# A change to a kernel

A Trainium2 kernel in raw Bass. Each change is traced through the code before it is run; then its result is given, and at the end why.

## The inputs

From the reference program:

~~~python
kernel_name = 'mk_decoder_preln_d1_seqx_r8_1b7959'
~~~

The reference program's inputs, by name, type and shape:

~~~text
x: float32 [128, 64, 128]
ctx_1024: float32 [128, 64, 128]
L0_attn_wq: float32 [128, 128]
L0_attn_bq: float32 [128]
L0_attn_wk: float32 [128, 128]
L0_attn_bk: float32 [128]
L0_attn_wv: float32 [128, 128]
L0_attn_bv: float32 [128]
L0_attn_wo: float32 [128, 128]
L0_attn_bo: float32 [128]
L0_xattn_Wq: float32 [128, 128]
L0_xattn_bq: float32 [128]
L0_xattn_Wk: float32 [128, 128]
L0_xattn_bk: float32 [128]
L0_xattn_Wv: float32 [128, 128]
L0_xattn_bv: float32 [128]
L0_xattn_Wo: float32 [128, 128]
L0_xattn_bo: float32 [128]
L0_ffn_norm_scale: float32 [128]
L0_ffn_w_router: float32 [8, 128]
L0_ffn_w_up: float32 [8, 512, 128]
L0_ffn_w_down: float32 [8, 128, 256]
~~~

## The kernel

This version passes the check below. Parts that the changes do not touch are left out, as marked.

~~~python
from contextlib import ExitStack
import math
import concourse.bass as bass
from concourse import mybir
F32, BF16 = mybir.dt.float32, mybir.dt.bfloat16
I32, U32 = mybir.dt.int32, mybir.dt.uint32
ALU = mybir.AluOpType
ACT = mybir.ActivationFunctionType
AX = mybir.AxisListType
P = 128
B, L, E, H = 128, 64, 128, 16
D = E // H
D1 = D + 1
T = B * L
NT = T // P
GT = 4
NG = NT // GT
GW = GT * P
NE, HID, TOPK = 8, 256, 2
LAGS = 5
NPAIR = NE * (NE - 1) // 2
NPW = 32
NXI = NPAIR
# ... lines 24 to 30 left out
DEST, EXPERT, GATE, SLOPE, MEAN = E, E + 1, E + 3, E + 5, E + 6
# ... lines 32 to 36 left out
RANKED = [8, 11, 14, 17, 18, 19]
STORED = [9, 10, 11, 12, 13]
NB = len(BATCHES)
# ... lines 40 to 45 stand in the diff
OCT = P // (B - EARLY_B)
PITCH = L * (2 * L + 1)
HEADS = [(0, 6), (6, 11), (11, 16)]
def need(eng, sem, count):
    if not (isinstance(count, int) and count <= 0):
        eng.wait_ge(sem, count)
def bcast_rows(ap, rows, width):
    return bass.AP(ap.tensor, 0, [[0, rows], [1, width]])
def build(nc, x, ctx_t, ctx_r, wqkv_p, b_all, wo, wq2, wk2, wv2t, wo2, bq2, bk2, bv2, scale, w_router, w_up, w_down,
          tri, stri, ident, iota, dest, walk, place, late_in, out):
    with ExitStack() as ctx:
        def sb(name, shape, dt=F32):
            return ctx.enter_context(nc.sbuf_tensor(name, shape, dt))
        def sem(name):
            return ctx.enter_context(nc.semaphore(name))
        def sems(name, n):
            return [sem(f"{name}{i}") for i in range(n)]
# ... lines 63 to 67 left out
        wo_s, wq2_s, wk2_s, wv2t_s, wo2_s = (sb(n, [P, E]) for n in ("wo_s", "wq2_s", "wk2_s", "wv2t_s", "wo2_s"))
        bq2_s, bk2_s, bv2_s, scale_s = sb("bq2_s", [P, 1]), sb("bk2_s", [P, 1]), sb("bv2_s", [P, 1]), sb("scale_s", [P, 1])
        wvo_s, bv2_wide = sb("wvo_s", [P, E]), sb("bv2_wide", [P, P])
        wr_s = sb("wr_s", [P, NE])
# ... lines 72 to 78 left out
        tri_s, stri_s, id_s = sb("tri_s", [P, P]), sb("stri_s", [P, P]), sb("id_s", [P, P])
        iota_s = sb("iota_s", [P, 162])
        row_of, tile_of_row, row_weight = (iota_s[:, 159 + j:160 + j] for j in range(3))
        iota2 = sb("iota2", [P, P, 2], BF16)
        tile2 = sb("tile2", [P, NT], BF16)
# ... lines 84 to 89 left out
        dest_s = sb("dest_s", [P, NT], U32)
        ones_f = sb("ones_f", [P, P])
        stri_b, ones_b = sb("stri_b", [P, P], BF16), sb("ones_b", [P, P], BF16)
        ones3 = sb("ones3", [P, P], BF16)
# ... lines 94 to 96 left out
        vo_f, vo_r, vo_a, vo_b = (sb(f"vo_{n}", [3, E]) for n in ("f", "r", "a", "b"))
        vo_p = [sb(f"vo_p{i}", [3, E], BF16) for i in range(3)]
        vo3 = sb("vo3", [P, E], BF16)
# ... lines 100 to 108 left out
        qk = [sb(f"qk{i}", [P, GT, 2 * E]) for i in range(2)]
# ... lines 110 to 117 left out
        oT = sb("oT", [P, GW])
# ... lines 119 to 122 left out
        x2T, q2T, k2T = sb("x2T", [P, GW]), sb("q2T", [P, GW]), sb("k2T", [P, GW])
        ct = [sb(f"ct{i}", [P, GW]) for i in range(2)]
        gd = [sb(f"gd{i}", [P, GT, 2, L]) for i in range(2)]
        mean, mean_early, mean_late = (sb(n, [P, L]) for n in ("mean", "mean_early", "mean_late"))
        top8, top_at, top_f = sb("top8", [P, 8]), sb("top_at", [P, 8], U32), sb("top_f", [P, 8])
# ... lines 128 to 130 left out
        circ = [sb(f"circ{i}", [P, GT, P]) for i in range(2)]
        u = [sb(f"u{i}", [P, GT, E]) for i in range(2)]
        st_e, mv_e = sb("st_e", [P, GT, 6]), sb("mv_e", [P, NT, 2])
        vv_e, rs_e = sb("vv_e", [P, 2, NT]), sb("rs_e", [P, 2, NT])
# ... lines 135 to 140 stand in the diff
        gap, gap_e, gap_s = (sb(n, [P, NT]) for n in ("gap", "gap_e", "gap_s"))
        used = [sb(f"used{i}", [P, NPAIR]) for i in range(2)]
        rank = sb("rank", [P, NT])
# ... lines 144 to 152 left out
        select = sb("select", [P, NT + NXI])
        row_u = sb("row_u", [P, NT + NXI], U32)
# ... lines 155 to 162 left out
        class Selection:
            def __init__(self, p):
                def tile(at, width):
                    first_col = (p * (7 * NE + 2 * NPAIR) + at) * MAXB
# ... lines 167 to 170 left out
                self.pos, self.mine = tile(7 * NE, NPAIR), tile(7 * NE + NPAIR, NPAIR)
# ... lines 172 to 192 left out
        hidT = ct
        eq, gt = [sb(f"eq{i}", [P, 2, TOPK]) for i in range(2)], [sb(f"gt{i}", [P, 2]) for i in range(2)]
        bank = [ctx.enter_context(nc.psum_tensor(f"bank{i}", [P, 512], F32)) for i in range(8)]
        settled = sem("settled")
# ... lines 197 to 203 stand in the diff
        a_ex = sem("a_ex")
        a_mr, a_nb, c_mr, c_nb = sem("a_mr"), sem("a_nb"), sem("c_mr"), sem("c_nb")
        a_tr, a_xT, a_proj, a_pev, a_f, a_outer = (sem(n) for n in ("a_tr", "a_xT", "a_proj", "a_pev", "a_f", "a_outer"))
        b_run, b_mul, b_red = sem("b_run"), sem("b_mul"), sem("b_red")
        c_den, c_on, c_tr, c_oT, c_y, c_x1, c_st, c_mv, c_ve, c_rs = (
            sem(n) for n in ("c_den", "c_on", "c_tr", "c_oT", "c_y", "c_x1", "c_st", "c_mv", "c_ve", "c_rs"))
        d_xh, d_tr, d_xT, d_k, d_kT, d_q, d_qT, d_gram, d_gd = (
            sem(n) for n in ("d_xh", "d_tr", "d_xT", "d_k", "d_kT", "d_q", "d_qT", "d_gram", "d_gd"))
        gram_out = sems("gram_out", 2)
        diag_in, mean_ch, mean_mm, prob_e = sem("diag_in"), sem("mean_ch"), sem("mean_mm"), sem("prob_e")
        prob_out, circ_0, circ_in = sem("prob_out"), sem("circ_0"), sems("circ_in", 2)
        fold_wide, fold_mm, fold_w, fold_ch = (sem(n) for n in ("fold_wide", "fold_mm", "fold_w", "fold_ch"))
        e_v, e_u, e_y, e_x2, e_st, e_mv, e_ve, e_rs = (
            sem(n) for n in ("e_v", "e_u", "e_y", "e_x2", "e_st", "e_mv", "e_ve", "e_rs"))
        e_root, e_nb, e_vr, e_ms = sem("e_root"), sem("e_nb"), sem("e_vr"), sem("e_ms")
        f_xr, f_tr, f_xT, f_sc = (sem(n) for n in ("f_xr", "f_tr", "f_xT", "f_sc"))
        f_sel = sems("f_sel", 2)
        s_exp, s_cnt, s_pos, s_used, s_mine, s_slot, s_go = (
            sem(n) for n in ("s_exp", "s_cnt", "s_pos", "s_used", "s_mine", "s_slot", "s_go"))
        s_gate, s_ready = sem("s_gate"), sem("s_ready")
        xs_out = sem("xs_out")
        early_0 = sem("early_0")
        cleared, made, w_scaled = sem("cleared"), sem("made"), sem("w_scaled")
        o_low, o_tile, o_part, o_whole, o_mm = (sem(n) for n in ("o_low", "o_tile", "o_part", "o_whole", "o_mm"))
        e_mr, e_s = sem("e_mr"), sem("e_s")
        r_ch, r_mm, r_idx = sem("r_ch"), sem("r_mm"), sem("r_idx")
        x_tr, x_xT, x_up, x_silu, x_h, x_ht, x_hT, x_dn, x_xl, x_y = (
            sem(n) for n in ("x_tr", "x_xT", "x_up", "x_silu", "x_h", "x_ht", "x_hT", "x_dn", "x_xl", "x_y"))
        x_eq, x_gt, x_z, x_acc = sem("x_eq"), sem("x_gt"), sem("x_z"), sem("x_acc")
# ... lines 233 to 235 left out
        b_o2 = bias3[:, 4 * E:5 * E]
        b_vo = vo3[:].unsqueeze(1).broadcast_to([P, GT, E])
        def settle(eng):
            eng.sem_inc(settled, 1)
        def grp(n, i=None):
            if i is None:
                return n, n % 2, n // 2
            return 2 * i + n, n % 2, i + n // 2
# ... lines 244 to 282 left out
        dyn = bass.ds
        block = ctx.enter_context(nc.Block())
        @block.sync
        def _(sp):
# ... lines 287 to 293 left out
            for dst, src in ((id_s[:], ident), (bias_f, bcast_rows(b_all, 3, NBIAS)), (wqkv[:], wqkv_p)):
                sp.dma_start(dst, src).then_inc(const_in, 16)
            for dst, src in ((wo_s[:], wo), (wq2_s[:], wq2), (wk2_s[:], wk2), (wv2t_s[:], wv2t),
# ... lines 297 to 300 left out
                sp.dma_start(dst, src).then_inc(w_in, 16)
                n_w += 16
            assert n_w == N_W
            with sp.Fori(1, NG // 2) as i:
                x_load(i)
            for k in range(2):
                sp.dma_start(ct[k][:], ctx_t[:, k * GW:(k + 1) * GW]).then_inc(ct_in[k], 16)
            def gram_store(g, p, r):
                sp.wait_ge(d_gd, g + 1)
                settle(sp)
                need(sp, gram_out[p], 16 * r)
                sp.dma_start(bass.AP(gram_d.tensor, g * (GT * P * 2 * L), [[2 * L, P], [P * 2 * L, GT], [1, 2 * L]]),
                             gd[p][:].rearrange("p t a b -> p t (a b)")).then_inc(gram_out[p], 16)
            def gram_and_context(i):
                for k in range(2):
                    g, p, r = grp(k, i)
                    gram_store(g, p, r)
                    sp.wait_ge(d_k, g + 1)
                    sp.dma_start(ct[p][:], ctx_t[:, bass.ds((g + 2) * GW, GW)]).then_inc(ct_in[p], 16)
            def diagonals(first, last):
                for k in range(2):
                    sp.wait_ge(gram_out[k], 16 * last // 2)
                a, n = first * 2 * GT, (last - first) * 2 * GT
                sp.dma_start(diag[a:a + n], bass.AP(gram_d.tensor, a * L * 2 * L, [[L * 2 * L, n], [2 * L + 1, L], [1, L]])
                             ).then_inc(diag_in, 16)
            for first, last in DIAG_PARTS:
                if first == 0:
                    gram_and_context(0)
# ... lines 329 to 335 stand in the diff
                    sp.dma_start(bass.AP(gram_t.tensor, first_b * PITCH, [[2 * L, L], [2 * PITCH, GT], [1, 2 * L]]),
                                 gd[g % 2][h * L:(h + 1) * L].rearrange("p t a b -> p t (a b)")).then_inc(gram_out[g % 2], 16)
            for k in range(2):
# ... lines 339 to 353 stand in the diff
            sp.wait_ge(prob_out, 16)
# ... lines 355 to 360 stand in the diff
                sp.wait_ge(f_xr, t + GT)
                sp.wait_ge(e_ms, 2 * b + 2)
                sp.wait_ge(s_gate, 2 * b + 3)
# ... lines 364 to 375 stand in the diff
                    row_store(STORED.index(g))
            for g in range(len(STORED), NG):
                row_store(g)
        @block.gpsimd
        def _(pool):
            pool.memset(mean_early[:], 0.0).then_inc(early_0, 1)
            pool.memset(bias3[:], 0.0).then_inc(padded, 1)
            pool.memset(vo3[:], 0.0).then_inc(padded, 1)
            pool.memset(ones3[:], 1.0).then_inc(setup, 1)
            pool.memset(power[:], -0.5).then_inc(setup, 1)
            for k in range(2):
                pool.memset(v9[k][:], 1.0).then_inc(setup, 1)
            pool.memset(ones_f[:], 1.0).then_inc(setup, 1)
# ... lines 389 to 392 left out
            pool.wait_ge(setup, 5)
            def rstd(g, p, stats, seen, ve, ve_sem, rs, rs_sem, mr, mr_sem, nb, nb_sem, normed):
# ... lines 395 to 397 left out
                nc.gpsimd.tensor_scalar(ve[:], stats[p][:, :, 1], 1.0, LN_EPS, ALU.mult, ALU.add).then_inc(ve_sem, 1)
# ... lines 399 to 407 left out
            def outer_product(g, p, r, k):
# ... lines 409 to 412 left out
                nc.gpsimd.tensor_tensor(qk[p][:, k, :], ex[k % 2][:], rl[k % 2][:], ALU.add).then_inc(a_f, 1)
# ... lines 414 to 417 left out
                nc.gpsimd.tensor_tensor(
                    outer[k], v9[k % 2][:].unsqueeze(3).broadcast_to([P, H, D1, D]),
                    kk.unsqueeze(2).broadcast_to([P, H, D1, D]), ALU.mult).then_inc(a_outer, 1)
# ... lines 421 to 436 left out
            def cross_slot(n):
                e = cross_stage(n, 0)
                if e:
                    g, p, r = e
                    own = slice(GT * g, GT * g + GT)
# ... lines 442 to 449 left out
                    nc.gpsimd.tensor_tensor(mr_e[:, own], mv_e[:, own, 0], rs_e[:, 0, own], ALU.mult).then_inc(e_mr, 1)
                    pool.wait_ge(e_mr, g + 1)
                    nc.gpsimd.tensor_scalar(nb_e[:, own], mr_e[:, own], -1.0, None, ALU.mult).then_inc(e_nb, 1)
# ... lines 453 to 470 left out
            pool.wait_ge(xs_out, 16 * NG)
# ... lines 472 to 484 left out
        def _(act):
            def a_evac_xT(g, p, r):
                act.wait_ge(a_tr, g + 1)
                need(act, a_proj, GT * g)
                nc.scalar.activation(xT[:], bank[0][:], ACT.Copy).then_inc(a_xT, 1)
            def a_evac_proj(g, p, r, k):
# ... lines 491 to 496 left out
                nc.scalar.activation(v9[k % 2][:, :, 0:D], bank[1][:, 2 * E:3 * E].rearrange("p (h d) -> p h d", h=H),
                                     ACT.Copy).then_inc(a_pev, 1)
                act.wait_ge(a_pev, 3 * t + 1)
                nc.scalar.activation(ex[k % 2][:], ex[k % 2][:], ACT.Exp, scale=-1.0).then_inc(a_ex, 1)
            def norm(g, p, rs, nb, nb_sem, dst, dst_sem):
                act.wait_ge(nb_sem, g + 1)
                for k in range(GT):
                    nc.scalar.activation(dst[:, k, :], X[:, bass.ds(GT * g + k, 1), :].rearrange("p a b -> p (a b)"),
# ... lines 505 to 510 stand in the diff
                    a_evac_proj(*a1, 0)
                if d:
# ... lines 513 to 515 left out
                if c:
                    act.wait_ge(c_tr, c[0] + 1)
                    need(act, c_y, c[0])
                    nc.scalar.activation(oT[:], bank[5][:], ACT.Copy).then_inc(c_oT, 1)
                if a1:
                    a_evac_proj(*a1, 1)
                if d:
                    act.wait_ge(d_k, d[0] + 1)
# ... lines 524 to 527 left out
                    nc.scalar.activation(x2T[:], bank[5][:], ACT.Copy).then_inc(d_xT, 1)
# ... lines 529 to 539 left out
                if d:
                    g, p, r = d
                    act.wait_ge(d_gram, g + 1)
                    need(act, gram_out[p], 16 * r)
# ... lines 544 to 560 stand in the diff
                    need(act, f_sc, g)
                    nc.scalar.activation(xrT[:], bank[3][:], ACT.Copy).then_inc(f_xT, 1)
                if m:
                    g, p, r = m
                    act.wait_ge(e_nb, g + 1)
                    for t in range(GT * g, GT * g + GT):
                        nc.scalar.activation(xs[:, t, 0:E], X[:, t, :], ACT.Identity, bias=nb_e[:, t:t + 1],
# ... lines 568 to 571 left out
                    nc.scalar.activation(X[:, GT * g:GT * g + GT, :].rearrange("p t e -> p (t e)"),
                                         zero[:, 0:1].broadcast_to([P, GW]), ACT.Copy).then_inc(cleared, 1)
# ... lines 574 to 576 left out
                if n == NG + 3:
                    act.wait_ge(w_in, N_W + 16 * NE)
                    nc.scalar.activation(w_up_s, w_up_s, ACT.Copy, scale=scale_s[:, 0:1]).then_inc(w_scaled, 1)
            cross_slots(cross_slot)
            for b in range(NT // NSORT):
                act.wait_ge(o_tile, b + 1)
                need(act, o_mm, b - 1)
                nc.scalar.activation(is_row[b % 2][:, :, 0], is_tile[b % 2], ACT.Copy, scale=row_of).then_inc(o_part, 1)
            def expert_slot(n, i):
                xt, up, ht = (expert_stage(n, i, k) for k in (2, 1, 0))
                if xt:
# ... lines 588 to 592 left out
                    nc.scalar.activation(xgT[p][:, 0:wide], bank[0][:, 0:wide], ACT.Copy).then_inc(x_xT, 1)
# ... lines 594 to 599 left out
                if ht:
# ... lines 601 to 604 left out
                    nc.scalar.activation(hidT[p][:], bank[5][:], ACT.Copy).then_inc(x_hT, 1)
# ... lines 606 to 611 left out
        def _(dve):
            def split_biases():
                dve.wait_ge(const_in, 48)
                n = 0
                def step(ins):
                    nonlocal n
                    n += 1
                    ins.then_inc(bias_ch, 1)
                    dve.wait_ge(bias_ch, n)
# ... lines 621 to 627 left out
                dve.wait_ge(padded, 2)
# ... lines 629 to 647 left out
            def times_q(g, p, r, k):
                t = GT * g + k
                need(dve, b_red, t)
                for c, (lo, hi) in enumerate(HEADS):
                    n_h = hi - lo
                    dve.wait_ge(b_run, 3 * t + c + 1)
                    qq = qk[p][:, k, lo * D:hi * D].rearrange("p (h d) -> p h d", h=n_h)
                    nc.vector.tensor_tensor(
                        R[:, lo:hi], bank[2 + c][:, 0:n_h * D1 * D].rearrange("p (h e d) -> p h e d", h=n_h, e=D1),
                        qq.unsqueeze(2).broadcast_to([P, n_h, D1, D]), ALU.mult).then_inc(b_mul, 1)
                dve.wait_ge(b_mul, 3 * t + 3)
# ... lines 659 to 668 stand in the diff
                    need(dve, c_on, g)
                    nc.vector.tensor_scalar(den[:], nd[p][:, :, :, D].rearrange("p t h -> p (t h)"), ATT_EPS, None, ALU.add
                                            ).then_inc(c_den, 1)
# ... lines 672 to 675 left out
                    nc.vector.tensor_tensor(
                        on[:].rearrange("p t (h d) -> p (t h) d", h=H), nd[p][:, :, :, 0:D].rearrange("p t h d -> p (t h) d"),
                        rden[:].unsqueeze(2).broadcast_to([P, GT * H, D]), ALU.mult).then_inc(c_on, 1)
                if b:
                    times_q(*b, 1)
                if a0:
                    g, p, r = a0
                    dve.wait_ge(x_in[p], 16 * r + 16)
# ... lines 684 to 689 stand in the diff
                    g, p, r = c
                    dve.wait_ge(c_y, g + 1)
                    dve.wait_ge(a_xh, GT * g + GT)
                    xg = X[:, bass.ds(GT * g, GT), :]
                    nc.vector.tensor_tensor(xg, xg, bank[6][:].rearrange("p (t e) -> p t e", t=GT), ALU.add
                                            ).then_inc(c_x1, 1)
                    dve.wait_ge(c_x1, c[0] + 1)
                    stats(c[0], c[1], st_c, c_st, mv_c, c_mv, c_nb, 1)
# ... lines 698 to 733 stand in the diff
                n += 1
                ins.then_inc(mean_ch, 1)
                if wait:
                    dve.wait_ge(mean_ch, n)
# ... lines 738 to 744 stand in the diff
            dve.wait_ge(mean_mm, 1)
            mean_step(nc.vector.max(top8[:], bank[4][:, 0:L]))
            mean_step(nc.vector.max_index(top_at[:], top8[:], bank[4][:, 0:L]))
            mean_step(nc.vector.tensor_copy(top_f[:], top_at[:]))
            mean_step(nc.vector.tensor_tensor(kept_k, iota_s[:, 0:L].unsqueeze(1).broadcast_to([P, LAGS, L]),
                                              top_f[:, 0:LAGS].unsqueeze(2).broadcast_to([P, LAGS, L]), ALU.is_equal))
            mean_step(nc.vector.tensor_reduce(keep[:], kept_k.rearrange("p k l -> p l k"), AX.X, ALU.add))
            dve.wait_ge(mean_mm, 2)
            mean_step(nc.vector.tensor_tensor(mean[:], bank[3][:, 0:L], mean_early[:], ALU.add), False)
            mean_step(nc.vector.tensor_scalar(away[:], keep[:], 1.0, 1e30, ALU.subtract, ALU.mult))
            mean_step(nc.vector.tensor_tensor(scores[:], mean[:], away[:], ALU.add))
# ... lines 756 to 758 left out
            mean_step(nc.vector.tensor_reduce(prob_sum[:], prob[:], AX.X, ALU.add))
# ... lines 760 to 762 left out
            mean_step(nc.vector.tensor_scalar(prob2[:, :, 0:1], prob[:, 0:1].unsqueeze(1).broadcast_to([P, 2, 1]),
                                              prob_r[:, 0:1], None, ALU.mult), False)
            assert n == MEAN_STEPS
            def tiles(ap, m, w):
                return ap.unsqueeze(1).broadcast_to([P, m, w])
            def each(ap, m, w):
                return ap.unsqueeze(2).broadcast_to([P, m, w])
            def first_choice(b, t, m):
                at, chain, sel = SEL_PICKED * (b // 2), f_sel[b % 2], selection[b % 2]
                own = slice(t, t + m)
                sc = bank[4 + 2 * (b % 2)][:, 0:m * NE].rearrange("p (m e) -> p m e", e=NE)
                dve.wait_ge(f_sc, (t + m) // GT)
                nc.vector.tensor_reduce(top[:, 0, own], sc, AX.X, ALU.max).then_inc(chain, 1)
                dve.wait_ge(chain, at + 1)
                nc.vector.tensor_tensor(sel.equal[:, 0:m], sc, each(top[:, 0, own], m, NE), ALU.is_equal).then_inc(chain, 1)
                dve.wait_ge(chain, at + 2)
                nc.vector.tensor_tensor(sel.cand[:, 0:m], sel.equal[:, 0:m], tiles(rev[:], m, NE), ALU.mult).then_inc(chain, 1)
                dve.wait_ge(chain, at + 3)
                nc.vector.tensor_reduce(first[:, 0, own], sel.cand[:, 0:m], AX.X, ALU.max).then_inc(chain, 1)
# ... lines 782 to 784 left out
            def second_choice(b, t, m):
                at, chain, sel = SEL_PICKED * (b // 2), f_sel[b % 2], selection[b % 2]
                own = slice(t, t + m)
                sc = bank[4 + 2 * (b % 2)][:, 0:m * NE].rearrange("p (m e) -> p m e", e=NE)
                dve.wait_ge(chain, at + 5)
                nc.vector.scalar_tensor_tensor(sel.masked[:, 0:m], sel.chosen[0][:, 0:m], -3e38, sc, ALU.mult, ALU.add).then_inc(chain, 1)
                dve.wait_ge(chain, at + SEL_SCORED)
                nc.vector.tensor_reduce(top[:, 1, own], sel.masked[:, 0:m], AX.X, ALU.max).then_inc(chain, 1)
                dve.wait_ge(chain, at + 7)
                nc.vector.tensor_tensor(sel.equal[:, 0:m], sel.masked[:, 0:m], each(top[:, 1, own], m, NE), ALU.is_equal).then_inc(chain, 1)
                nc.vector.tensor_tensor(gap[:, own], top[:, 1, own], top[:, 0, own], ALU.subtract).then_inc(chain, 1)
                dve.wait_ge(chain, at + 8)
                nc.vector.tensor_tensor(sel.cand[:, 0:m], sel.equal[:, 0:m], tiles(rev[:], m, NE), ALU.mult).then_inc(chain, 1)
                dve.wait_ge(chain, at + 10)
                nc.vector.tensor_reduce(first[:, 1, own], sel.cand[:, 0:m], AX.X, ALU.max).then_inc(chain, 1)
# ... lines 800 to 802 left out
            def pairs_of_rows(b, t, m):
                at, chain, sel = SEL_PICKED * (b // 2), f_sel[b % 2], selection[b % 2]
                own = slice(t, t + m)
# ... lines 806 to 822 left out
            def slots_of_rows(b, t, m):
                own = slice(t, t + m)
# ... lines 825 to 890 left out
            for b in range(NT // NSORT):
                own = slice(b * NSORT, (b + 1) * NSORT)
# ... lines 893 to 938 left out
            def expert_slot(n, i):
# ... lines 940 to 969 left out
                if down:
                    j, t, q, r = down
                    p = (n - 1) % 2
                    if i is None and j < 0:
                        for h in range(2):
# ... lines 975 to 980 left out
                            nc.vector.tensor_tensor(acc, acc, bank[6 + p][:, h * P:(h + 1) * P], ALU.add).then_inc(x_acc, 1)
                        dve.wait_ge(x_acc, 2 * (j + XS) + 2)
                        nc.vector.engine_nop().then_inc(x_y, 1)
                    else:
# ... lines 985 to 991 left out
                        nc.vector.tensor_tensor(yg[y], bank[6 + p][:, 0:P], z[p], ALU.add).then_inc(x_y, 1)
            expert_slots(dve, expert_slot)
        @block.tensor
        def _(pe):
            def mm(o, l, r, start=True, stop=True):
                return nc.tensor.matmul(o, l, r, start=start, stop=stop, skip_group_check=True)
            def transposes(o, src):
                for k in range(GT):
                    last = nc.tensor.transpose(o[:, k * P:(k + 1) * P], src[:, k, :], id_s[:])
                return last
            def running_sums(g, p, r, k):
                t = GT * g + k
                pe.wait_ge(a_outer, t + 1)
                for c, (lo, hi) in enumerate(HEADS):
                    need(pe, b_mul, 3 * (t - 1) + c + 1)
                    mm(bank[2 + c][:, 0:(hi - lo) * D1 * D], tri_s[:], outer[k][:, lo:hi].rearrange("p h e d -> p (h e d)")
                       ).then_inc(b_run, 1)
            def project(g, p, r, k):
# ... lines 1010 to 1013 left out
                mm(bank[1][:, 0:3 * E], ones3[:], b_qkv, True, False)
                mm(bank[1][:, 0:3 * E], xT[:, k * P:(k + 1) * P], wqkv[:], False, True).then_inc(a_proj, 1)
            def slot(n, i):
# ... lines 1017 to 1023 left out
                if a1:
                    if i is None and a1[0] == 0:
                        pe.wait_ge(setup, 5)
                        pe.wait_ge(bias_ch, 8)
                    project(*a1, 0)
                if d:
# ... lines 1030 to 1035 stand in the diff
                if c:
                    pe.wait_ge(c_on, c[0] + 1)
                    transposes(bank[5], on).then_inc(c_tr, 1)
                if b:
                    running_sums(*b, 2)
                if c:
# ... lines 1042 to 1047 stand in the diff
                    last.then_inc(c_y, 1)
                if a1:
                    project(*a1, 2)
# ... lines 1051 to 1056 left out
                if d:
                    pe.wait_ge(d_xT, d[0] + 1)
                    pe.wait_ge(d_kT, d[0] + 1)
                    mm(bank[7][:], wq2_s[:], x2T[:]).then_inc(d_q, 1)
                if a1:
                    project(*a1, 3)
                if i is None and n == -1:
# ... lines 1064 to 1069 stand in the diff
                    if i is not None:
                        pe.wait_ge(c_x1, g + 2)
                    else:
                        pe.wait_ge(c_x1, min(g + 2, NG))
                    for k in range(GT):
                        for h in range(2):
                            cols = slice(k * P + h * L, k * P + h * L + L)
                            last = mm(bank[6][h * L:h * L + L, k * L:(k + 1) * L], k2T[:, cols], q2T[:, cols])
# ... lines 1078 to 1097 stand in the diff
                    g, p, r = e
                    pe.wait_ge(e_u, g + 1)
# ... lines 1100 to 1115 stand in the diff
                    need(pe, f_xT, g)
                    for k in range(GT):
                        last = nc.tensor.transpose(bank[3][:, k * P:(k + 1) * P], xs[:, GT * g + k, 0:E], id_s[:])
                    last.then_inc(f_tr, 1)
                if sc:
# ... lines 1121 to 1125 left out
                    for k in range(GT):
                        last = mm(bank[4 + 2 * (b % 2)][:, (at + k) * NE:(at + k + 1) * NE], xrT[:, k * P:(k + 1) * P], wr_s[:])
                    last.then_inc(f_sc, 1)
                for b, t, m in batches_at(COUNTED, n):
                    counts = bank[5 + 2 * (b % 2)]
                    pe.wait_ge(f_sel[b % 2], SEL_PICKED * (b // 2) + SEL_PICKED)
                    need(pe, s_used, b)
                    mm(counts[:, 0:m * NPAIR], stri_b[:], picked[:, t:t + m, 0:NPAIR], True, False)
                    for k in range(m):
# ... lines 1135 to 1141 stand in the diff
            pe.wait_ge(r_ch, TILE_READY)
            mm(bank[2][:, 0:NXI], ones_f[0:NPAIR, :], wide_f[0:NPAIR, NPAIR:2 * NPAIR]).then_inc(r_mm, 1)
            for b in range(NT // NSORT):
# ... lines 1145 to 1147 left out
                for k in range(NSORT):
                    last = mm(bank[1][:, 0:P], is_row[b % 2][:, k // 2, :, :, k % 2], is_low[b % 2][:, k // 2, :, k % 2],
                              b + k == 0, b * NSORT + k == NT - 1)
                last.then_inc(o_mm, 1)
            pe.wait_ge(r_ch, ROWS_READY)
            mm(bank[3][:, 0:NT + NXI], row_t, select[:]).then_inc(r_mm, 1)
            pe.wait_ge(r_ch, BEGUN_READY)
            mm(bank[4][:, 0:5 * NT], ones_f[0:NPAIR, :], begun[0:NPAIR].rearrange("p m j -> p (m j)")).then_inc(r_mm, 1)
            pe.wait_ge(r_ch, MASK_READY)
            nc.tensor.transpose(bank[6][:, 0:P], new_mask[:], id_s[:]).then_inc(r_mm, 1)
            packs = [None, None, None]
            def load_experts(which, at):
                packs[which] = nc.tensor.value_load(pack_i[0:1, dyn(at, 1)], min_val=0, max_val=(NE * NE) ** PACK - 1)
            def weights(n, i, shift, h, first, width):
                j = n + shift
                if i is None and j < 0:
# ... lines 1164 to 1166 left out
                expert = (packs[which] >> (6 * k + 3 * h)) & (NE - 1)
                return w_s[:, first:][:, dyn(expert * W_E, width)]
            def expert_slot(n, i):
# ... lines 1170 to 1179 left out
                if tr:
# ... lines 1181 to 1183 left out
                    for h, (qq, rr) in enumerate(new_pair(j) if new else [(q, r)]):
                        pe.wait_ge(xg_in[qq], 16 * rr + 16)
                        last = nc.tensor.transpose(bank[0][:, h * P:(h + 1) * P], xg[qq][:, 0:E], id_s[:])
                    last.then_inc(x_tr, 1)
# ... lines 1188 to 1195 left out
                if ht:
# ... lines 1197 to 1199 left out
                    for k in range(4):
                        last = nc.tensor.transpose(bank[5][:, k * P:(k + 1) * P],
                                                   hid[p][k // 2][:, k % 2 * P:(k % 2 + 1) * P], id_s[:])
                    last.then_inc(x_ht, 1)
                if down:
# ... lines 1205 to 1208 left out
                    for k in range(4):
                        h = k // 2
                        to = h if new else 0
                        last = mm(bank[6 + p][:, to * P:(to + 1) * P], hidT[p][:, k * P:(k + 1) * P],
# ... lines 1213 to 1226 left out
    for last, now in zip(walk, walk[1:]):
# ... lines 1228 to 1233 left out
PAIR_AT, HELD, FRESH = pair_walk()
# ... lines 1235 to 1241 left out
N_W = 17 * 16
# ... lines 1243 to 1247 left out
def _arrays(**v):
# ... lines 1249 to 1258 left out
    before = np.zeros((NPAIR + 1, NPAIR))
# ... lines 1260 to 1265 left out
    for k, pair in enumerate(PAIR_AT):
        last = [before[ends(k - 1, h)] if k else 0 for h in range(2)]
        walk[k] = [before[k], before[ends(k, 0)] - last[0], before[ends(k, 1)] - last[1],
                   before[ends(k, FRESH[k])] if k else before[0], np.arange(NPAIR) == pair]
        step = [a - b for a, b in zip(HELD[k], HELD[k - 1] if k else [0, 0])]
# ... lines 1271 to 1310 left out
~~~

## The check

Each version is built for the chip and then run in the instruction-level simulator with its race detector on. The run must end, and the outputs must be finite and agree with the reference within bounds. A version can fail by a data race, a semaphore race, a deadlock, NaN or inf, wrong values, a read of memory that it has not written, or a refusal by the build. The simulator fills memory that was never written with NaN and refuses most reads of bytes that still belong to an earlier tile.

## Change 1, to the kernel above

~~~diff
--- before.py
+++ after.py
@@ -40,6 +40,7 @@
 MAXB = max(ng for _, ng in BATCHES) * GT
 SEL_SCORED, SEL_GAP, SEL_PICKED = 6, 9, 15
 NSORT = 16
+PRE, EARLY_V = 6, 3
 LN_EPS, ATT_EPS, RMS_EPS = 1e-5, 1e-6, 1e-6
 DIAG_PARTS = [(0, 8), (8, 14)]
 EARLY_B = 2 * GT * DIAG_PARTS[-1][1]
@@ -135,6 +136,10 @@
         vr_e, mr_e, nb_e, power2 = sb("vr_e", [P, NT]), sb("mr_e", [P, NT]), sb("nb_e", [P, NT]), sb("power2", [P, 2, GT])
         xs = sb("xs", [P, NT, ROW])
         xrT = sb("xrT", [P, GW])
+        u_early = [qk[i // 2][:].rearrange("p t e -> p (t e)")[:, i % 2 * GW:(i % 2 + 1) * GW].rearrange("p (t e) -> p t e", t=GT)
+                   for i in range(PRE - 2)]
+        def u_of(g):
+            return u_early[g] if g < PRE - 2 else u[g % 2]
         rev = sb("rev", [P, NE])
         picked = sb("picked", [P, NT, NPW], BF16)
         top, first = sb("top", [P, TOPK, NT]), sb("first", [P, TOPK, NT])
@@ -197,7 +202,7 @@
         const_in = sem("const_in")
         w_in = sem("w_in")
         bias_ch = sem("bias_ch")
-        setup, padded = sem("setup"), sem("padded")
+        setup, padded, ready = sem("setup"), sem("padded"), sem("ready")
         x_in = sems("x_in", 2)
         ct_in = sems("ct_in", 2)
         a_st, a_mv, a_ve, a_rs, a_xh = sem("a_st"), sem("a_mv"), sem("a_ve"), sem("a_rs"), sem("a_xh")
@@ -329,7 +334,13 @@
                 with sp.Fori(max(first // 2, 1), last // 2) as i:
                     gram_and_context(i)
                 diagonals(first, last)
+            def ctx_load(g, p, r):
+                sp.dma_start(ct[p][:], ctx_r[:, dyn(g * GW, GW)]).then_inc(ct_in[p], 16)
             for g in (NG - 2, NG - 1):
+                if g == NG - 1:
+                    sp.wait_ge(d_k, NG)
+                    for early in range(2):
+                        ctx_load(*grp(early))
                 sp.wait_ge(d_gd, g + 1)
                 for h in range(2):
                     first_b = (g - DIAG_PARTS[-1][1]) * 2 * GT + h
@@ -339,15 +350,13 @@
                 sp.wait_ge(gram_out[k], 16 * (DIAG_PARTS[-1][1] // 2) + 32)
             sp.dma_start(late, bass.AP(gram_t.tensor, 0, [[PITCH // OCT, P], [2 * L + 1, L // OCT], [1, L]])
                          ).then_inc(diag_in, 16)
-            def ctx_load(g, p, r):
-                sp.dma_start(ct[p][:], ctx_r[:, dyn(g * GW, GW)]).then_inc(ct_in[p], 16)
+            for g in range(2, PRE - 1):
+                sp.wait_ge(e_v, g - 1)
+                ctx_load(*grp(g))
             def circ_load(g, p, r):
                 for h in range(2):
                     src = bass.AP(prob_d.tensor, g * (GT * 2 * 2 * L) + (h * 2 * L + 1), [[1, L], [2 * 2 * L, GT], [1, L]])
                     sp.dma_start(circ[p][h * L:(h + 1) * L, :, h * L:(h + 1) * L], src).then_inc(circ_in[p], 16)
-            sp.wait_ge(d_k, NG)
-            for g in range(2):
-                ctx_load(*grp(g))
             sp.wait_ge(mean_ch, MEAN_STEPS)
             sp.dma_start(bass.AP(prob_d.tensor, 0, [[2 * L, P], [1, 2 * L]]), prob2[:].rearrange("p a l -> p (a l)")
                          ).then_inc(prob_out, 16)
@@ -355,6 +364,8 @@
             sp.wait_ge(circ_0, 2)
             for g in range(2):
                 circ_load(*grp(g))
+            sp.wait_ge(e_v, PRE - 2)
+            ctx_load(*grp(PRE - 1))
             def row_store(g):
                 b = next(b for b, (gb, ng) in enumerate(BATCHES) if gb <= g < gb + ng)
                 t = GT * g
@@ -364,12 +375,13 @@
                 sp.dma_start(bass.AP(xs_d.tensor, t * P * ROW, [[ROW, P], [P * ROW, GT], [1, ROW]]),
                              xs[:, t:t + GT, :]).then_inc(xs_out, 16)
             for g in range(NG - 2):
-                sp.wait_ge(e_v, g + 1)
-                ctx_load(*grp(g + 2))
+                if g + 2 >= PRE:
+                    sp.wait_ge(e_v, g + 1)
+                    ctx_load(*grp(g + 2))
                 sp.wait_ge(e_y, g + 1)
                 circ_load(*grp(g + 2))
-                if g < NE // 2:
-                    own = slice(2 * g, 2 * g + 2)
+                if PRE - 2 <= g < PRE - 2 + NE // 2:
+                    own = slice(2 * (g - PRE + 2), 2 * (g - PRE + 2) + 2)
                     sp.dma_start(w_up_s[:, own], w_up[:, own]).then_inc(w_in, 16)
                     sp.dma_start(w_down_s[:, own], w_down[:, own]).then_inc(w_in, 16)
                 if g in STORED:
@@ -505,6 +517,9 @@
                                          ACT.Identity, bias=nb[p][:, k:k + 1], scale=rs[p][:, k:k + 1]).then_inc(dst_sem, 1)
             def slot(n, i):
                 a0, a1, c, d = (stage(n, i, s) for s in (2, 1, -1, -2))
+                if i is None and n == 1:
+                    act.wait_ge(fold_mm, 1)
+                    nc.scalar.activation(wvo_s[:], bank[7][:, 0:E], ACT.Copy).then_inc(fold_w, 1)
                 if a1:
                     a_evac_xT(*a1)
                 if a1:
@@ -544,17 +559,22 @@
                     nc.scalar.activation(gd[p][:], bank[6][:, 0:GT * L].rearrange("p (t l) -> p t l", t=GT)
                                          .unsqueeze(2).broadcast_to([P, GT, 2, L]), ACT.Copy, scale=1.0 / E).then_inc(d_gd, 1)
             slots(act, slot)
+            def copy_u(g):
+                act.wait_ge(e_v, g + 1)
+                if g >= PRE:
+                    act.wait_ge(e_y, g - 1)
+                nc.scalar.activation(u_of(g).rearrange("p t e -> p (t e)") if g < PRE - 2 else
+                                     u[g % 2][:].rearrange("p t e -> p (t e)"), bank[g % 2][:], ACT.Copy).then_inc(e_u, 1)
+            for g in range(EARLY_V):
+                copy_u(g)
             act.wait_ge(mean_ch, MEAN_EXP)
             nc.scalar.activation(prob[:], scores[:], ACT.Exp, bias=neg_max[:, 0:1]).then_inc(prob_e, 1)
-            act.wait_ge(fold_mm, 1)
-            nc.scalar.activation(wvo_s[:], bank[1][:, 0:E], ACT.Copy).then_inc(fold_w, 1)
+            for g in range(EARLY_V, PRE):
+                copy_u(g)
             def cross_slot(n):
                 v, m, f = cross_stage(n, 1), cross_stage(n, -1), cross_stage(n, -2)
-                if v:
-                    g, p, r = v
-                    act.wait_ge(e_v, g + 1)
-                    need(act, e_y, g - 1)
-                    nc.scalar.activation(u[p][:].rearrange("p t e -> p (t e)"), bank[0][:], ACT.Copy).then_inc(e_u, 1)
+                if v and v[0] >= PRE:
+                    copy_u(v[0])
                 if f:
                     g = f[0]
                     act.wait_ge(f_tr, g + 1)
@@ -659,10 +679,41 @@
                 if k == 0:
                     need(dve, c_on, g - 1)
                 nc.vector.tensor_reduce(nd[p][:, k], R[:], AX.X, ALU.add).then_inc(b_red, 1)
+            def constants():
+                dve.wait_ge(w_in, N_W)
+                dve.wait_ge(setup, 5)
+                nc.vector.tensor_copy(xs[:, :, DEST:DEST + 1].bitcast(U32), dest_s[:].unsqueeze(2)).then_inc(s_gate, 1)
+                nc.vector.tensor_copy(bv2_wide[:], bv2_s[:, 0:1].broadcast_to([P, P])).then_inc(fold_wide, 1)
+                nc.vector.tensor_scalar(wr_s[:], wr_s[:], scale_s[:, 0:1], None, ALU.mult).then_inc(ready, 1)
+                nc.vector.tensor_copy(stri_b[:], stri_s[:]).then_inc(ready, 1)
+                nc.vector.tensor_scalar(select[:, 0:NT], iota_s[:, 0:NT], tile_of_row, row_weight, ALU.is_equal, ALU.mult).then_inc(ready, 1)
+                nc.vector.tensor_copy(iota2[:], iota_s[:, 0:P].unsqueeze(2).broadcast_to([P, P, 2])).then_inc(ready, 1)
+                nc.vector.tensor_copy(tile2[:], iota_s[:, 0:NT]).then_inc(ready, 1)
+                nc.vector.tensor_copy(ones_b[:], ones_f[:]).then_inc(ready, 1)
+                nc.vector.tensor_scalar(rev[:], iota_s[:, 0:NE], -1.0, float(NE), ALU.mult, ALU.add).then_inc(ready, 1)
+            def split_fold():
+                dve.wait_ge(fold_mm, 1)
+                n = 0
+                def step(ins):
+                    nonlocal n
+                    n += 1
+                    ins.then_inc(fold_ch, 1)
+                    dve.wait_ge(fold_ch, n)
+                step(nc.vector.tensor_copy(vo_f[:], bank[6][0:3, 0:E]))
+                step(nc.vector.tensor_copy(vo_p[0][:], vo_f[:]))
+                step(nc.vector.tensor_tensor(vo_r[:], vo_f[:], vo_p[0][:], ALU.subtract))
+                step(nc.vector.tensor_copy(vo_p[1][:], vo_r[:]))
+                step(nc.vector.tensor_tensor(vo_a[:], vo_r[:], vo_p[1][:], ALU.subtract))
+                step(nc.vector.tensor_copy(vo_p[2][:], vo_a[:]))
+                step(nc.vector.tensor_scalar(vo_b[:], vo_p[0][:], id_s[0:3, 0:1], None, ALU.mult))
+                step(nc.vector.scalar_tensor_tensor(vo_r[:], vo_p[1][:], id_s[0:3, 1:2], vo_b[:], ALU.mult, ALU.add))
+                step(nc.vector.scalar_tensor_tensor(vo3[0:3, :], vo_p[2][:], id_s[0:3, 2:3], vo_r[:], ALU.mult, ALU.add))
             def slot(n, i):
                 a0, a1, b, c = (stage(n, i, s) for s in (2, 1, 0, -1))
                 if b:
                     times_q(*b, 0)
+                if i is None and n == 1:
+                    split_fold()
                 if c:
                     g, p, r = c
                     dve.wait_ge(b_red, GT * g + GT)
@@ -684,6 +735,8 @@
                     stats(g, p, st_a, a_st, mv_a, a_mv, a_nb, 1)
                 if i is None and n == FIRST:
                     split_biases()
+                if i is None and n == -1:
+                    constants()
                 if b:
                     times_q(*b, 2)
                 if c:
@@ -698,36 +751,9 @@
                 if b:
                     times_q(*b, 3)
             slots(dve, slot)
-            dve.wait_ge(w_in, N_W)
-            nc.vector.tensor_copy(xs[:, :, DEST:DEST + 1].bitcast(U32), dest_s[:].unsqueeze(2)).then_inc(s_gate, 1)
-            nc.vector.tensor_copy(bv2_wide[:], bv2_s[:, 0:1].broadcast_to([P, P])).then_inc(fold_wide, 1)
-            nc.vector.tensor_scalar(wr_s[:], wr_s[:], scale_s[:, 0:1], None, ALU.mult).then_inc(setup, 1)
-            nc.vector.tensor_copy(stri_b[:], stri_s[:]).then_inc(setup, 1)
-            nc.vector.tensor_scalar(select[:, 0:NT], iota_s[:, 0:NT], tile_of_row, row_weight, ALU.is_equal, ALU.mult).then_inc(setup, 1)
-            nc.vector.tensor_copy(iota2[:], iota_s[:, 0:P].unsqueeze(2).broadcast_to([P, P, 2])).then_inc(setup, 1)
-            nc.vector.tensor_copy(tile2[:], iota_s[:, 0:NT]).then_inc(setup, 1)
-            nc.vector.tensor_copy(ones_b[:], ones_f[:]).then_inc(setup, 1)
-            nc.vector.tensor_scalar(rev[:], iota_s[:, 0:NE], -1.0, float(NE), ALU.mult, ALU.add).then_inc(setup, 1)
-            dve.wait_ge(setup, 12)
+            dve.wait_ge(ready, 7)
             dve.wait_ge(s_used, 1)
             dve.wait_ge(made, 3)
-            def split_fold():
-                dve.wait_ge(fold_mm, 1)
-                n = 0
-                def step(ins):
-                    nonlocal n
-                    n += 1
-                    ins.then_inc(fold_ch, 1)
-                    dve.wait_ge(fold_ch, n)
-                step(nc.vector.tensor_copy(vo_f[:], bank[2][0:3, 0:E]))
-                step(nc.vector.tensor_copy(vo_p[0][:], vo_f[:]))
-                step(nc.vector.tensor_tensor(vo_r[:], vo_f[:], vo_p[0][:], ALU.subtract))
-                step(nc.vector.tensor_copy(vo_p[1][:], vo_r[:]))
-                step(nc.vector.tensor_tensor(vo_a[:], vo_r[:], vo_p[1][:], ALU.subtract))
-                step(nc.vector.tensor_copy(vo_p[2][:], vo_a[:]))
-                step(nc.vector.tensor_scalar(vo_b[:], vo_p[0][:], id_s[0:3, 0:1], None, ALU.mult))
-                step(nc.vector.scalar_tensor_tensor(vo_r[:], vo_p[1][:], id_s[0:3, 1:2], vo_b[:], ALU.mult, ALU.add))
-                step(nc.vector.scalar_tensor_tensor(vo3[0:3, :], vo_p[2][:], id_s[0:3, 2:3], vo_r[:], ALU.mult, ALU.add))
             n = 0
             def mean_step(ins, wait=True):
                 nonlocal n
@@ -738,7 +764,6 @@
             dve.wait_ge(early_0, 1)
             dve.wait_ge(diag_in, 16 * len(DIAG_PARTS))
             mean_step(nc.vector.tensor_reduce(mean_early[0:EARLY_B], diag[0:EARLY_B].rearrange("p t l -> p l t"), AX.X, ALU.add), False)
-            split_fold()
             dve.wait_ge(diag_in, 16 * len(DIAG_PARTS) + 16)
             mean_step(nc.vector.tensor_reduce(mean_late[:], late.rearrange("p t l -> p l t"), AX.X, ALU.add), False)
             assert n == MEAN_READY
@@ -1030,6 +1055,9 @@
                     g, p, r = d
                     pe.wait_ge(ct_in[p], 16 * r + 16)
                     need(pe, d_qT, g)
+                    if i is None and g == 0:
+                        pe.wait_ge(fold_w, 1)
+                        pe.wait_ge(fold_ch, 9)
                     mm(bank[7][:], wk2_s[:], ct[p][:]).then_inc(d_k, 1)
                 if a1:
                     project(*a1, 1)
@@ -1042,6 +1070,8 @@
                     g = c[0]
                     pe.wait_ge(c_oT, g + 1)
                     need(pe, d_gd, g - 1)
+                    if i is None and g == 0:
+                        pe.wait_ge(fold_ch, 1)
                     mm(bank[6][:], ones3[:], b_o, True, False)
                     for k in range(GT):
                         last = mm(bank[6][:, k * P:(k + 1) * P], oT[:, k * P:(k + 1) * P], wo_s[:], False, k == GT - 1)
@@ -1064,6 +1094,11 @@
                     pe.wait_ge(w_in, N_W)
                 if a1:
                     running_sums(*a1, 0)
+                if i is None and n == 0:
+                    pe.wait_ge(fold_wide, 1)
+                    mm(bank[7][:, 0:E], wv2t_s[:], wo2_s[:])
+                    mm(bank[6][:, 0:E], ones3[:], b_o2, True, False)
+                    mm(bank[6][:, 0:E], bv2_wide[:], wo2_s[:], False, True).then_inc(fold_mm, 1)
                 if d:
                     g = d[0]
                     pe.wait_ge(d_qT, g + 1)
@@ -1078,20 +1113,24 @@
                     last.then_inc(d_gram, 1)
             pe.wait_ge(const_in, 48)
             slots(pe, slot)
-            pe.wait_ge(w_in, N_W)
+            def v_product(g, p, r):
+                pe.wait_ge(ct_in[p], 16 * (NG // 2 + 1) + 16 * r)
+                need(pe, e_u, g - 1)
+                mm(bank[p][:], ones3[:], b_vo, True, False)
+                for k in range(GT):
+                    last = mm(bank[p][:, k * P:(k + 1) * P], ct[p][:, k * P:(k + 1) * P], wvo_s[:], False, k == GT - 1)
+                last.then_inc(e_v, 1)
             pe.wait_ge(a_pev, 3 * NT)
             pe.wait_ge(b_mul, 3 * NT)
-            pe.wait_ge(fold_wide, 1)
-            mm(bank[1][:, 0:E], wv2t_s[:], wo2_s[:])
-            mm(bank[2][:, 0:E], ones3[:], b_o2, True, False)
-            mm(bank[2][:, 0:E], bv2_wide[:], wo2_s[:], False, True).then_inc(fold_mm, 1)
+            for g in range(EARLY_V):
+                v_product(*grp(g))
             pe.wait_ge(mean_ch, 1)
             mm(bank[4][:, 0:L], ones_f[:], mean_early[:], True, False)
             pe.wait_ge(mean_ch, MEAN_READY)
             mm(bank[4][:, 0:L], ones_f[:], mean_late[:], False, True).then_inc(mean_mm, 1)
             mm(bank[3][:, 0:L], late_of, mean_late[:]).then_inc(mean_mm, 1)
-            pe.wait_ge(fold_w, 1)
-            pe.wait_ge(fold_ch, 9)
+            for g in range(EARLY_V, PRE):
+                v_product(*grp(g))
             def cross_slot(n):
                 v, e, f, sc = (cross_stage(n, k) for k in (1, 0, -2, -3))
                 if e:
@@ -1100,16 +1139,10 @@
                     pe.wait_ge(circ_in[p], 32 * r + 32)
                     need(pe, e_x2, g)
                     for k in range(GT):
-                        last = mm(bank[2][:, k * P:(k + 1) * P], circ[p][:, k, :], u[p][:, k, :])
+                        last = mm(bank[2][:, k * P:(k + 1) * P], circ[p][:, k, :], u_of(g)[:, k, :])
                     last.then_inc(e_y, 1)
-                if v:
-                    g, p, r = v
-                    pe.wait_ge(ct_in[p], 16 * (NG // 2 + 1) + 16 * r)
-                    need(pe, e_u, g)
-                    mm(bank[0][:], ones3[:], b_vo, True, False)
-                    for k in range(GT):
-                        last = mm(bank[0][:, k * P:(k + 1) * P], ct[p][:, k * P:(k + 1) * P], wvo_s[:], False, k == GT - 1)
-                    last.then_inc(e_v, 1)
+                if v and v[0] >= PRE:
+                    v_product(*v)
                 if f:
                     g, p, r = f
                     pe.wait_ge(f_xr, GT * g + GT)
@@ -1135,7 +1168,7 @@
                         last = mm(counts[:, (k + 1) * NPAIR:(m + 1) * NPAIR], ones_b[:],
                                   picked[:, t + k:t + k + 1, 0:NPAIR].broadcast_to([P, m - k, NPAIR]), False, k == m - 1)
                     last.then_inc(s_cnt, 1)
-            pe.wait_ge(setup, 11)
+            pe.wait_ge(ready, 7)
             cross_slots(cross_slot)
             pe.wait_ge(r_ch, START_READY)
             mm(bank[0][:, 0:NPAIR], ones_f[0:NPAIR, :], wide_f[0:NPAIR, 0:NPAIR]).then_inc(r_mm, 1)
~~~

### Trace

1. Hunks in order.
 - PRE=6 and EARLY_V=3 are added.
 - `u_early` is four views of `qk[0]` and `qk[1]`, and `u_of(g)` picks them for g<4.
 - Semaphore `ready` is added.
 - SP: `ctx_load` moves earlier (groups 0,1 before the last gram store; 2,3,4 after `late`; 5 after the circ loads; 6 to 15 in the loop). The w_up/w_down loads shift from g=0..3 to g=4..7.
 - ACT: the `wvo_s` copy moves to slot n==1 and reads bank 7. `copy_u` reads banks 0/1 for groups 0..2, then Exp, then 3..5, then the cross slots.
 - DVE: `constants()` moves to slot -1 and `split_fold()` to slot 1, reading bank 6. Waits become `ready` 7.
 - PE: the fold matmuls move to slot 0 in banks 7 and 6, with new waits in c and d. `v_product` alternates banks 0/1, six run before the cross slots, and `ready` replaces `setup` 11.

2. Sizes: NT=64, NG=16, GT=4, GW=512. Each `qk` tensor has 4*256=1024 fp32 per partition. `u_early[0..3]` are qk[0] 0:512, qk[0] 512:1024, qk[1] 0:512 and qk[1] 512:1024. They are disjoint, 3-D, and `u_of(g)[:, k, :]` is [P,128], as before. No space is added.

3. Are the constants ready at slot -1? `dve.wait_ge(w_in, N_W)` covers the weight-load list; SP issues it before the `x_load` loop, so it does not depend on slots. `dve.wait_ge(setup, 5)`: Pool prints five setup increments (ones3, power, two v9, ones_f), so 5 is all of them and `ones_f` is written. The old 12 was 5+7; the seven moved increments now go to `ready`, matching both waits for 7. The targets (xs, wr_s, stri_b, select, iota2, tile2, ones_b, rev, bv2_wide) are tensors of their own. `s_gate` still receives one increment here.

4. Can the fold hang? PE slot 0 waits `fold_wide` 1, from DVE slot -1. Before it, `running_sums(*a1, 0)` for group 1 needs ACT and Pool work of slot 0 and DVE's times_q of group 0. None of these waits for the fold. ACT slot 1 and DVE slot 1 then wait `fold_mm` 1. DVE's `times_q(*b, 0)` ahead of it needs the running sums PE issued before the fold. No cycle.

5. Do the fold banks clash? Bank 6's printed slot users are c (`c_y`, first at n=1) and gram (d, first at n=2); bank 7's are `d_k` and `d_q` (n=2). In slot 0 neither is in use. `b_o2` comes from split_biases, covered by `pe.wait_ge(bias_ch, 8)` at n=-1. The last bank 6 matmul carries `fold_mm`, and the PE page of the Trainium skill says matmuls complete in program order, so bank 7's result has landed too.

6. What holds back the reuse of bank 6? DVE's first step reads it and sets `fold_ch` 1; PE waits `fold_ch` 1 before c writes for g=0. Bank 7: PE waits `fold_w` 1 and `fold_ch` 9 under `if i is None and g == 0`. The body of `slots` is left out, so would a loop at n=2 lose that wait? Even then, ACT copies wvo_s at the head of slot 1, ahead of `a_evac_xT`, whose xT PE consumes in slot 1 projections. DVE finishes split_fold, waiting on each step, before the `c_on` that PE awaits in slot 1. So the order stands either way. `vo3` was memset under `padded`, which DVE waits for in split_biases.

7. Early context loads: `sp.wait_ge(d_k, NG)` means all sixteen reads of ct are done. `ct_in[p]` stands at 8*16=128 by then (one initial plus seven loop loads). `v_product` waits 16*9+16r: g=0 at 144, g=2 at 160, g=15 (r=7) at 256. SP loads 2,3,4 after e_v 1,2,3, 5 after e_v 4, and g+2 after e_v g+1 from g=4, which is group 6 after e_v 5. Each wait is the last reader of that ct buffer. All 16 groups are loaded once.

8. Is there a deadlock around the mean? PE runs v 0,1,2: v(2) needs ct load 2 (after e_v 1) and e_u 1. ACT, after its slots, runs copy_u 0,1,2 before `mean_ch`. SP's wait for e_v 3 is met before it waits `MEAN_STEPS`. Then PE does the mean matmuls in banks 4 and 3, ACT does Exp, and PE v(3) needs ct 3 (already issued) and e_u 2. v(5) needs ct 5, issued after SP's prob store, circ loads and e_v 4. The prob store depends on DVE and ACT's Exp, which precedes copy_u(3). That chain ends.

9. Banks 0 and 1: for g>=2 `need(pe, e_u, g - 1)` gives copy_u(g-2) done, the last reader of bank g%2. For g=0, bank 0's reader `a_evac_xT` was awaited by the projections; for g=1, `a_pev` 3*NT covers the proj evacuations that are printed. Bank 1 is rewritten later by the is_row matmuls; e(15) waits `e_u` 16 on PE first. No collision with DVE's banks 3/4.

10. Buffers u: copy_u(4) and copy_u(5) take u[0], u[1] for the first time. copy_u(6) waits `e_y` 5, so e(4) has read u[0]; copy_u(15) waits 14, so e(13) is done. PE's e waits `e_u` g+1. Group numbers here are Python ints, since `m` slices with them.

11. May ACT overwrite qk at copy_u(0)? It waits e_v 1; PE had waited `b_mul` 3*NT, the last DVE read of qk, and each `a_outer`, the Pool work on it. So the tensor's printed uses are finished. Do other names share qk? `late`, `kept_k` and `w_up_s` are views whose definitions are in lines left out, so this is not decidable. An overlap with the w_up/w_down loads would be covered: they begin at g=4, after `e_y` 5, when e(0..3) have read u_early. The Selection buffers wait `f_sc`, after e(3) in PE order.

12. The w loads: g=4..7 gives eight DMAs, 128, matching ACT's `N_W + 16 * NE`; own runs 0:2 to 6:8. DVE's and PE's waits for N_W precede them.

13. Mean chain: removing split_fold between the first two mean steps leaves independent outputs, mean_early and mean_late, and MEAN_READY is unchanged because split_fold counted on `fold_ch`.

14. Weighing: no fault follows from the printed lines. The riskiest access is `u_early` in qk, closed by PE's `b_mul` 3*NT wait ahead of e_v; the residual doubt is unseen aliases of qk. Forecast: the version is expected to pass.

Verdict before the run: it passes the check (chance of passing: 80 in 100).

### Result

The version passed the check.

## Why change 1 passed

A near version failed with a data race:

~~~text
PsumBankConflict: PSUM bank conflict (core 0): DVE READ(bank7) and the earlier Activation READ(bank7) both use PSUM bank 7, partitions 0-31, and nothing orders them: the earlier instruction is Activation instruction #47 and engine DVE is only synchronized with Activation instructions through #37.
Prior Instruction I-1961 : ACT Activation wait:S[fold_mm]>=1 out=[dt.float32@wvo_s_set:[[128, 128], [1, 128]]] in=[dt.float32@bank7_set:[[512, 128], [1, 128]], 0, 1, 0] func=ActivationFunctionType.Copy  update:S[fold_w]++1
[cut]
~~~

From that version to this one:

~~~diff
--- before.py
+++ after.py
@@ -700,5 +700,5 @@
                     ins.then_inc(fold_ch, 1)
                     dve.wait_ge(fold_ch, n)
-                step(nc.vector.tensor_copy(vo_f[:], bank[7][0:3, E:2 * E]))
+                step(nc.vector.tensor_copy(vo_f[:], bank[6][0:3, 0:E]))
                 step(nc.vector.tensor_copy(vo_p[0][:], vo_f[:]))
                 step(nc.vector.tensor_tensor(vo_r[:], vo_f[:], vo_p[0][:], ALU.subtract))
@@ -1071,4 +1071,6 @@
                     pe.wait_ge(c_oT, g + 1)
                     need(pe, d_gd, g - 1)
+                    if i is None and g == 0:
+                        pe.wait_ge(fold_ch, 1)
                     mm(bank[6][:], ones3[:], b_o, True, False)
                     for k in range(GT):
@@ -1096,6 +1098,6 @@
                     pe.wait_ge(fold_wide, 1)
                     mm(bank[7][:, 0:E], wv2t_s[:], wo2_s[:])
-                    mm(bank[7][:, E:2 * E], ones3[:], b_o2, True, False)
-                    mm(bank[7][:, E:2 * E], bv2_wide[:], wo2_s[:], False, True).then_inc(fold_mm, 1)
+                    mm(bank[6][:, 0:E], ones3[:], b_o2, True, False)
+                    mm(bank[6][:, 0:E], bv2_wide[:], wo2_s[:], False, True).then_inc(fold_mm, 1)
                 if d:
                     g = d[0]
~~~

The easiest place to break is the fold, where `fold_mm` releases two readers at once. ACT copies `wvo_s` from `bank[7][:, 0:E]`, and DVE's first `split_fold` step copies `vo_f`. After `fold_mm` neither waits for the other.

In the near version DVE read `bank[7][0:3, E:2 * E]`. The columns were disjoint, but the bank and partitions 0-31 were shared. The message names that pair: a DVE READ and the earlier Activation READ of bank 7, instruction I-1961, with DVE synchronized only through Activation #37 while the read is #47. The Trainium skill's PSUM page states the rule: two engines collide on one bank and quadrant, two reads and disjoint columns included.

The passing version puts the second product in `bank[6][:, 0:E]`, and DVE reads `bank[6][0:3, 0:E]`. The two reads may still overlap in time, but in different banks.

Bank 6 is next written by the first output projection. `pe.wait_ge(fold_ch, 1)` holds it until DVE's read is done. The `c_on` that DVE signals after `split_fold` in that slot, and PE awaits before its transposes, gives the same order. No run is shown of the bank 6 version without this `fold_ch` wait.

On a chip. No chip run of this version is shown, and a pass in the simulator leaves that open.

The trace in hindsight. Steps 5 and 6 decided it: they followed the fold through banks 6 and 7 and closed the reuse of bank 6 with `fold_ch` 1. They compared the fold only with the slot users of each bank. They never asked whether ACT and DVE, both released by `fold_mm`, read one bank together, which is where the near version failed; the bank split listed in step 1 is what answers it. Step 14 ranked `u_early` in `qk` as the riskiest access instead. Step 11 left aliases of `qk` open because the views are in left-out lines; the pass shows no fault from them in this run. Step 6 worked around the left-out body of `slots` by a second ordering path.

To carry over. When a PSUM product moves beside another and one semaphore releases readers on two engines, check that the readers use different banks (or quadrants) or are ordered. Then check that the new bank's next writer waits for its reader.
